# A change to a kernel

A Trainium2 kernel in raw Bass. Each change is traced through the code before it is run; then its result is given, and at the end why.

## The inputs

From the reference program:

~~~python
kernel_name = 'mk_decoder_preln_d4_seqx_r4_38baa7'
~~~

The reference program's inputs, by name, type and shape:

~~~text
x: float32 [16, 128, 256]
ctx_768: float32 [16, 128, 192]
L0_attn_Wq: float32 [256, 256]
L0_attn_bq: float32 [256]
L0_attn_Wk: float32 [256, 256]
L0_attn_bk: float32 [256]
L0_attn_Wv: float32 [256, 256]
L0_attn_bv: float32 [256]
L0_attn_Wo: float32 [256, 256]
L0_attn_bo: float32 [256]
L0_xattn_Wq: float32 [256, 256]
L0_xattn_bq: float32 [256]
L0_xattn_Wk: float32 [192, 256]
L0_xattn_bk: float32 [256]
L0_xattn_Wv: float32 [192, 256]
L0_xattn_bv: float32 [256]
L0_xattn_Wo: float32 [256, 256]
L0_xattn_bo: float32 [256]
L0_xattn_ln_gamma: float32 [256]
L0_xattn_ln_beta: float32 [256]
L0_ffn_Wr: float32 [256, 32]
L0_ffn_br: float32 [32]
L0_ffn_Wg_s: float32 [256, 128]
L0_ffn_bg_s: float32 [128]
L0_ffn_Wu_s: float32 [256, 128]
L0_ffn_bu_s: float32 [128]
L0_ffn_Wd_s: float32 [128, 256]
L0_ffn_bd_s: float32 [256]
L0_ffn_Wg: float32 [32, 256, 128]
L0_ffn_bg: float32 [32, 128]
L0_ffn_Wu: float32 [32, 256, 128]
L0_ffn_bu: float32 [32, 128]
L0_ffn_Wd: float32 [32, 128, 256]
L0_ffn_bd: float32 [32, 256]
L1_attn_W_q: float32 [256, 256]
L1_attn_W_k: float32 [256, 256]
L1_attn_W_v: float32 [256, 256]
L1_attn_W_o: float32 [256, 256]
L1_attn_centers: float32 [16, 64, 16]
L1_attn_log_scales: float32 [16, 64]
L1_attn_amplitudes: float32 [16, 64]
L1_xattn_Wq: float32 [256, 1024]
L1_xattn_Wk: float32 [192, 1024]
L1_xattn_Wv: float32 [192, 1024]
L1_xattn_Wo: float32 [1024, 256]
L1_xattn_bo: float32 [256]
L1_ffn_w_gate: float32 [1024, 256]
L1_ffn_w_up: float32 [1024, 256]
L1_ffn_w_down: float32 [256, 1024]
L2_attn_norm_w: float32 [256]
L2_attn_out_w_blk: float32 [256, 512]
L2_attn_out_b_blk: float32 [256]
L2_attn_f_in_w: float32 [1288, 256]
L2_attn_f_conv_w: float32 [768, 4]
L2_attn_f_conv_b: float32 [768]
L2_attn_f_dt_bias: float32 [8]
L2_attn_f_A_log: float32 [8]
L2_attn_f_D: float32 [8]
L2_attn_f_gnorm_w: float32 [512]
L2_attn_f_out_w: float32 [256, 512]
L2_attn_b_in_w: float32 [1288, 256]
L2_attn_b_conv_w: float32 [768, 4]
L2_attn_b_conv_b: float32 [768]
L2_attn_b_dt_bias: float32 [8]
L2_attn_b_A_log: float32 [8]
L2_attn_b_D: float32 [8]
L2_attn_b_gnorm_w: float32 [512]
L2_attn_b_out_w: float32 [256, 512]
L2_xattn_Wq: float32 [256, 512]
L2_xattn_Wk: float32 [192, 512]
L2_xattn_Wv: float32 [192, 512]
L2_xattn_Wout: float32 [512, 256]
L2_xattn_bout: float32 [256]
L2_ffn_Wg: float32 [256, 8]
L2_ffn_W1: float32 [8, 256, 512]
L2_ffn_W2: float32 [8, 512, 256]
L3_attn_proj_w: float32 [256, 256]
L3_attn_proj_b: float32 [256]
L3_attn_wq: float32 [16, 16, 16]
L3_attn_wk: float32 [16, 16, 16]
L3_xattn_Wq: float32 [256, 512]
L3_xattn_Wk: float32 [192, 512]
L3_xattn_Wv: float32 [192, 512]
L3_xattn_Wo: float32 [512, 256]
L3_xattn_bo: float32 [256]
L3_ffn_W_fc: float32 [1024, 256]
L3_ffn_b_fc: float32 [1024]
L3_ffn_A_fc: float32 [16, 256]
L3_ffn_B_fc: float32 [1024, 16]
L3_ffn_W_proj: float32 [256, 1024]
L3_ffn_b_proj: float32 [256]
L3_ffn_A_proj: float32 [16, 1024]
L3_ffn_B_proj: float32 [256, 16]
~~~

## The kernel

This version passes the check below. Parts that the changes do not touch are left out, as marked.

~~~python
from contextlib import ExitStack, contextmanager
import itertools
from itertools import count
import numpy as np
import concourse.bass as bass
from concourse import mybir
F32 = mybir.dt.float32
BF16 = mybir.dt.bfloat16
F32R = mybir.dt.float32r
I32 = mybir.dt.int32
ALU = mybir.AluOpType
ACT = mybir.ActivationFunctionType
AX = mybir.AxisListType
P = 128
BATCH, SEQ, DIM = 16, 128, 256
KD = DIM // P
CTX = 192
GROUP = 4
GROUPS = BATCH // GROUP
GT = GROUP * SEQ
TOKENS = BATCH * SEQ
PAD = 32
# ... lines 23 to 26 left out
def sl(i, n=P):
    return slice(i * n, (i + 1) * n)
# ... lines 29 to 31 left out
        self.turn = self.count = self.names = self.due = 0
        self.side, self.coming, self.issued, self.mine = "left", [], [0, 0], 1
# ... lines 34 to 37 left out
    k.turn = 1 - k.turn
# ... lines 39 to 93 left out
        self.engine, self.sem, self.count = engine, sem, 0
# ... lines 95 to 99 left out
    part = Part("load", "loaded")
    @part.sync
    def _(sp, s):
        for dst, src in pairs:
# ... lines 104 to 108 left out
    for dst, src in k.coming:
# ... lines 110 to 118 left out
    part = Part("land", "late")
    @part.sync
    def _(sp, s):
        for dst, src in late:
# ... lines 123 to 134 left out
    place, counts = [], {"act": 0, "dve": 0}
    for _, _, _, engine, _ in jobs:
        place.append((engine, counts[engine]))
        counts[engine] += 1
    part = Part(title, "product_ready act_took dve_took")
# ... lines 140 to 203 left out
def feature_jobs(dst, weights, source, rows, width, bias=None, n0=0):
# ... lines 205 to 222 left out
def row_stats(k, dve, link, source, measured):
    nc = k.nc
    for j in range(GROUP):
        last = nc.vector.bn_stats(k.stats[:, j, :], source(j))
    link(last)
    for j in range(GROUP):
        last = nc.vector.bn_aggr(k.moments[:, j, :], k.stats[:, j, :])
    link(last)
    link(nc.vector.tensor_scalar(k.rstd[:, :], k.moments[:, :, 1], LN_EPS, None, ALU.add))
    nc.vector.reciprocal(k.rstd[:, :], k.rstd[:, :]).then_inc(measured, 1)
# ... lines 233 to 235 left out
def norm_part(k, g, dst, banks=(0, 1), all_tokens=None):
    nc = k.nc
    part = Part("norm", "step measured rooted normed turned")
# ... lines 239 to 276 left out
def norm_phase(k, g, dst, all_tokens=None):
    side_by_side(k, (norm_part(k, g, dst, all_tokens=all_tokens), 1))
def sb(k, stack, name, shape, dtype=F32):
    k.names += 1
    return stack.enter_context(k.nc.sbuf_tensor(f"{name}_{k.names}", shape, dtype, side=k.side))
# ... lines 282 to 284 left out
    k.side = {"left": "right", "right": "left"}[mine]
    yield
    k.side = mine
# ... lines 288 to 318 left out
        side = sb(k, stack, "side", [P, 2])
# ... lines 320 to 322 left out
        xT = [k.xT, sb(k, stack, "xT", [P, KD, GT])]
# ... lines 324 to 367 left out
        def rows_of_x(g, j):
            return k.x[:, g * GROUP + j, :]
        slots = range(-GROUP - 1, BATCH + 2)
        reader = {"q": "act", "k": "act", "x": "act", "v": "dve"}
        order, taken_by, banks = {}, [], []
# ... lines 373 to 522 left out
                def normalise(g):
                    dve.wait_ge(s_["rooted"], g)
                    if g >= 2:
                        dve.wait_ge(s_["made"], order["x", g - 1, 1] + 1)
                    for j in range(GROUP):
                        v_.tensor_scalar(k.normed[:, j, :], rows_of_x(g, j), k.moments[:, j, 0:1], k.rstd[:, j:j + 1],
                                         ALU.subtract, ALU.mult).then_inc(s_["normed"], 1)
# ... lines 530 to 631 left out
def cross_attention(k, layer, heads, wo_name, bo_name, kept=None, ternary_ahead=False):
    nc = k.nc
    W = heads * 64
    T = W // P
# ... lines 636 to 654 left out
        xT = [k.xT, sb(k, stack, "xT", [P, KD, GT])]
# ... lines 656 to 670 left out
        def rows_of_x(g, j):
            return k.x[:, g * GROUP + j, :]
# ... lines 673 to 686 left out
        order = {("keys", 0, 0): 0, ("keys", 0, 1): 1} if kept is None else {}
# ... lines 688 to 872 left out
                def measure(g):
                    row_stats(k, dve, link, lambda j: rows_of_x(g, j), s_["measured"])
                def normalise(g):
                    dve.wait_ge(s_["rooted"], g + 1)
                    if g >= 1:
                        dve.wait_ge(s_["xturned"], KD * g)
                    for j in range(GROUP):
                        v_.tensor_scalar(k.normed[:, j, :], rows_of_x(g, j), k.moments[:, j, 0:1], k.rstd[:, j:j + 1],
                                         ALU.subtract, ALU.mult).then_inc(s_["normed"], 1)
# ... lines 882 to 935 left out
                def root(g):
                    act.wait_ge(s_["measured"], g + 1)
                    nc.scalar.activation(k.rstd[:, :], k.rstd[:, :], ACT.Sqrt).then_inc(s_["rooted"], 1)
                def take_x(g, kt):
                    act.wait_ge(s_["xturned"], KD * g + kt + 1)
                    bank = turned_bank(kt) if g in early else second_bank
                    nc.scalar.activation(xT[g % 2][:, kt, :], bank, ACT.Copy).then_inc(s_["x_took"], 1)
# ... lines 943 to 1017 left out
class Kept:
    JOBS = [(kind, g, i) for g in range(GROUPS) for kind in ("keys", "values") for i in range(2)]
# ... lines 1020 to 1023 left out
        self.keys, self.values = (nc.dram_tensor(f"{layer}_{m}", (GROUPS, P, 4 * 512), F32, kind="Internal").ap().rearrange(
            "g p (a n) -> g p a n", a=4) for m in ("keys", "values"))
        self.made, self.took = (stack.enter_context(nc.semaphore(f"{layer}_{m}")) for m in ("made", "took"))
        self.stored = [stack.enter_context(nc.semaphore(f"{layer}_stored{r}")) for r in range(ring)]
# ... lines 1028 to 1040 left out
        job, part = divmod(number, 3)
        kind, g, i = self.JOBS[job]
# ... lines 1043 to 1064 left out
        kind, g, i = self.JOBS[job]
        sp.wait_ge(self.took, job + 1)
        dst = (self.keys if kind == "keys" else self.values)[g][:, 2 * i:2 * i + 2, :]
# ... lines 1068 to 1074 left out
        self.flat = [w[:, :, :].rearrange("p a b -> p (a b)") for w in sources]
# ... lines 1076 to 1080 left out
def l0_xattn(k):
# ... lines 1082 to 1085 left out
    with ExitStack() as stack:
# ... lines 1087 to 1092 left out
        side = sb(k, stack, "side", [P, 2])
# ... lines 1094 to 1097 left out
        xT = [k.xT, sb(k, stack, "xT", [P, KD, GT])]
# ... lines 1099 to 1103 left out
        square, root, inverse = (sb(k, stack, m, [P, 4 * GROUP]) for m in ("square", "root", "inverse"))
# ... lines 1105 to 1123 left out
        def jobs_of(s):
            g, jj = group_of(s), step_of(s)
            first, second, late = (), (), []
            if in_group(g):
                if jj < 2:
                    first, second = ("qk", g, 2 * jj), ("qk", g, 2 * jj + 1)
                elif jj == 2:
                    first, second = ("v", g, 0), ("v", g, 1)
                else:
                    first, second = ("k", g, 0), ("k", g, 1)
# ... lines 1134 to 1143 left out
        order, taken_by, banks = {}, [], []
# ... lines 1145 to 1158 left out
        with phase(k, "attention", names) as (block, s_):
# ... lines 1160 to 1168 left out
            def _(pe):
# ... lines 1170 to 1217 left out
                def turn(b, r):
# ... lines 1219 to 1242 left out
                for s in slots:
                    first, second, late = jobs_of(s)
# ... lines 1245 to 1274 left out
            def _(dve):
# ... lines 1276 to 1356 left out
                def normalise(g):
                    if g >= 1:
                        dve.wait_ge(s_["made"], order["x", g - 1, 1] + 1)
                    for j in range(GROUP):
                        v_.tensor_scalar(k.normed[:, j, :], k.x[:, GROUP * g + j, :], k.moments[:, j, 0:1],
                                         inverse[:, 3 * GROUP + j:3 * GROUP + j + 1], ALU.subtract, ALU.mult).then_inc(s_["normed"], 1)
# ... lines 1363 to 1385 left out
                for s in slots:
                    first, second, late = jobs_of(s)
# ... lines 1388 to 1432 left out
            def _(act):
# ... lines 1434 to 1460 left out
                for s in slots:
                    first, second, late = jobs_of(s)
# ... lines 1463 to 1540 left out
def l0_ffn(k):
    nc = k.nc
    E, TOP, INNER = 32, 8, 128
# ... lines 1544 to 1556 left out
    with ExitStack() as stack:
# ... lines 1558 to 1561 left out
        before = sb(k, stack, "before", [P, P])
# ... lines 1563 to 1565 left out
        first = a + b + [(before[:, :], k.w["before"]), (inner[0][:, :], k.w["inner4"]), (inner[1][:, :], k.w["inner8"]),
# ... lines 1567 to 1577 left out
        xT = [k.xT, *(sb(k, stack, "xT", [P, KD, GT]) for _ in range(3))]
# ... lines 1579 to 1587 left out
        place = sb(k, stack, "place", [P, GROUP * TOP])
# ... lines 1589 to 1613 left out
        JOBS = (("x", 0, 0), ("x", 0, 1), ("route", 0), ("x", 1, 0), ("x", 1, 1), ("x", 2, 0), ("x", 2, 1),
# ... lines 1615 to 1654 left out
        with phase(k, "experts", names) as (block, s), ExitStack() as more:
            for r in range(4):
                s[f"wrote{r}"] = more.enter_context(nc.semaphore(f"experts_wrote{r}"))
# ... lines 1658 to 1716 left out
            def _(pe):
# ... lines 1718 to 1760 left out
                def turn(m):
# ... lines 1762 to 1764 left out
                    if m % BATCHED == 0:
# ... lines 1766 to 1768 left out
                        _, values = nc.values_load_multi_w_load_instructions(
# ... lines 1770 to 1821 left out
            def _(act):
                def root(i):
                    act.wait_ge(s["measured"], i - 1)
                    tiles = sl(i, GROUP)
                    nc.scalar.activation(rstd[:, tiles], rstd[:, tiles], ACT.Sqrt).then_inc(s["rooted"], 1)
# ... lines 1827 to 1868 left out
            def _(dve):
                v = nc.vector
                link = Link(dve, s["step"])
                def measure(i):
                    tiles, both = range(GROUP * i, GROUP * i + GROUP), sl(i, GROUP)
                    if i == 3:
                        dve.wait_ge(s["outered"], 1)
                    for t in tiles:
                        last = v.bn_stats(stats[:, t, :], k.x[:, t, :])
                    link(last)
                    for t in tiles:
                        last = v.bn_aggr(moments[:, t, :], stats[:, t, :])
                    link(last)
                    link(v.tensor_scalar(rstd[:, both], moments[:, both, 1], LN_EPS, None, ALU.add))
                    v.reciprocal(rstd[:, both], rstd[:, both]).then_inc(s["measured"], 1)
                def normalise(i):
                    dve.wait_ge(s["rooted"], i - 1)
                    for t in range(GROUP * i, GROUP * i + GROUP):
                        v.tensor_scalar(rows[:, t, :], k.x[:, t, :], moments[:, t, 0:1], rstd[:, t:t + 1], ALU.subtract, ALU.mult).then_inc(s["normed"], 1)
# ... lines 1888 to 1902 left out
                def mark(g):
                    T = SIZES[g]
# ... lines 1905 to 1932 left out
                def rank(g):
                    T = SIZES[g]
# ... lines 1935 to 1994 left out
                def combine(t, c):
                    if c == 0:
                        dve.wait_ge(k.gathered[t % 2], 16 * TOP * (t // 2 + 1))
                    last = v.scalar_tensor_tensor(k.x[:, t, :], rows[:, TOP * (t % 2) + c, :], share[:, t, c:c + 1], k.x[:, t, :], ALU.mult, ALU.add)
                    if c == TOP - 1:
                        last.then_inc(s["combined"], 1)
                    else:
                        link(last)
# ... lines 2003 to 2036 left out
def l2_ffn(k):
    nc = k.nc
    n = "L2_ffn_"
    E, INNER, TOP = 8, 512, TOKENS // 8
# ... lines 2041 to 2046 left out
    k.expert_back, k.tiles_back = back_dram, TILES
    with ExitStack() as stack:
# ... lines 2049 to 2051 left out
        same, earlier, before, inner, order = (sb(k, stack, m, [P, P]) for m in ("same", "earlier", "before", "inner", "order"))
# ... lines 2053 to 2055 left out
        first = a + kept.tables(stack) + [(dst[:], k.w[m]) for dst, m in constants] + [(starts[:, :, :], k.w["starts"])]
# ... lines 2057 to 2060 left out
        xT = sb(k, stack, "xT", [P, 2, 2, KD, P])
# ... lines 2062 to 2068 left out
        place = sb(k, stack, "place", [P, BATCH])
# ... lines 2070 to 2107 left out
        with phase(k, "route", names) as (block, s), ExitStack() as more:
# ... lines 2109 to 2135 left out
            def _(pe):
# ... lines 2137 to 2181 left out
                def turn(i):
# ... lines 2183 to 2259 left out
                    v.tensor_scalar(rows[:, t, :], k.x[:, t, :], moments[:, t, 0:1], rstd[:, t:t + 1], ALU.subtract, ALU.mult).then_inc(s["normed"], 1)
# ... lines 2261 to 2337 left out
def l3_ffn(k):
# ... lines 2339 to 2347 left out
    with ExitStack() as stack:
# ... lines 2349 to 2377 left out
        with phase(k, "feed", names) as (block, s):
# ... lines 2379 to 2387 left out
            def _(pe):
# ... lines 2389 to 2394 left out
                def turn(g):
# ... lines 2396 to 2491 left out
            def _(dve):
# ... lines 2493 to 2511 left out
                def measure(part):
                    tiles = measured_at[part]
                    for t in tiles:
                        last = v.bn_stats(stats[:, t, :], k.x[:, t, :])
                    link(last)
                    for t in tiles:
                        last = v.bn_aggr(moments[:, t, :], stats[:, t, :])
                    link(last)
                    these = slice(tiles[0], tiles[-1] + 1)
                    link(v.tensor_scalar(rstd[:, these], moments[:, these, 1], LN_EPS, None, ALU.add))
                    v.reciprocal(rstd[:, these], rstd[:, these]).then_inc(s["measured"], 1)
                def normalise(g):
                    dve.wait_ge(s["rooted"], min(g, 2) + 1)
                    if g >= 1:
                        dve.wait_ge(s["xturned"], g)
                    for j in range(GROUP):
                        t = g * GROUP + j
                        v.tensor_scalar(k.normed[:, j, :], k.x[:, t, :], moments[:, t, 0:1], rstd[:, t:t + 1],
                                        ALU.subtract, ALU.mult).then_inc(s["normed"], 1)
# ... lines 2531 to 2587 left out
            def _(act):
                def root(part):
                    tiles = slice(measured_at[part][0], measured_at[part][-1] + 1)
                    act.wait_ge(s["measured"], part + 1)
                    nc.scalar.activation(rstd[:, tiles], rstd[:, tiles], ACT.Sqrt).then_inc(s["rooted"], 1)
# ... lines 2593 to 2652 left out
def l1_attn(k):
    nc = k.nc
    H, D, C = 16, 16, 64
    PAIRS, T, R = H // 2, 2, 4
    VW, PW = D + 1, 2 * D
    n = "L1_attn_"
    yield []
    with ExitStack() as stack:
# ... lines 2661 to 2669 left out
        xT = k.xT
        qT, kT, q2, k2 = ([sb(k, stack, m, [P, T, GT]) for _ in range(2)] for m in ("qT", "kT", "q2", "k2"))
        values = [sb(k, stack, "values", [P, GROUP, H * VW + PAD - VW]) for _ in range(2)]
# ... lines 2673 to 2676 left out
        TOP, LAST = 8, BATCH - GROUP
# ... lines 2678 to 2706 left out
        JOBS = [w for g in SLOTS for w in slot_work(g) if w[0] != "round"]
# ... lines 2708 to 2717 left out
        with phase(k, "affinity", names) as (block, s):
# ... lines 2719 to 2726 left out
            def _(sp):
                for pairs, name in ((a, "wq_in"), (b, "wk_in"), (tables, "tables"), (c, "wv_in"), (d, "wo_in")):
                    for dst, src in pairs:
                        sp.dma_start(dst, src).then_inc(s[name], 16)
# ... lines 2731 to 2733 left out
            def _(pe):
# ... lines 2735 to 2742 left out
                def measure(work):
                    _, kind, g, t = work
                    at = ROUNDS.index(work)
                    if at:
                        round_done(pe, "exped", ROUNDS[at - 1])
                    pe.wait_ge(s["squared"], COPIES.index((kind, g, T - 1)) + 1)
                    if kind == "k":
                        for r in range(R):
                            every = shift_parts[:, R * t + r, :].unsqueeze(1).broadcast_to([P, GROUP, P])
                            nc.tensor.matmul(k.ps[:, r, :], ones[:, :], every, start=True, stop=False)
                    for part in range(2):
                        source = ((kT, k2) if kind == "k" else (qT, q2))[part][g % 2]
                        table = ((key_centers, key_where) if kind == "k" else (centers, where))[part]
                        if kind == "q":
                            for r in range(R):
                                rows = sl(r, PAD)
                                last = nc.tensor.matmul(k.ps[:, r, :], table[rows, t, :], source[rows, t, :], start=part == 0, stop=part == 1)
                        else:
                            for j in range(GROUP):
                                for r in range(R):
                                    rows = sl(r, PAD)
                                    last = nc.tensor.matmul(k.ps[:, r, sl(j)], source[rows, t, sl(j)], table[rows, t, :], start=False,
                                                            stop=part == 1 and j == GROUP - 1)
                    last.then_inc(s["rounds"], 1)
# ... lines 2767 to 2836 left out
            def _(act):
# ... lines 2838 to 2849 left out
                def take(job):
                    kind, g, i = job
                    job_made(act, job)
                    if kind == "x":
                        nc.scalar.activation(xT[:, i, :], bank(job), ACT.Copy).then_inc(s["act_took"], 1)
# ... lines 2855 to 2862 left out
                def root(g):
                    act.wait_ge(s["measured"], g + 1)
                    nc.scalar.activation(k.rstd[:, :], k.rstd[:, :], ACT.Sqrt).then_inc(s["rooted"], 1)
# ... lines 2866 to 2883 left out
            def _(dve):
# ... lines 2885 to 2928 left out
                def measure(g):
                    for j in range(GROUP):
                        last = v.bn_stats(k.stats[:, j, :], row(g, j))
                    link(last)
                    for j in range(GROUP):
                        last = v.bn_aggr(k.moments[:, j, :], k.stats[:, j, :])
                    link(last)
                    if g:
                        dve.wait_ge(s["rooted"], g)
                    link(v.tensor_scalar(k.rstd[:, :], k.moments[:, :, 1], LN_EPS, None, ALU.add))
                    v.reciprocal(k.rstd[:, :], k.rstd[:, :]).then_inc(s["measured"], 1)
                def norm(g):
                    dve.wait_ge(s["rooted"], g + 1)
# ... lines 2942 to 2970 left out
                def combine(i, c):
                    t = LAST + i
                    if c == 0:
                        dve.wait_ge(k.gathered[t % 2], 16 * TOP * (t // 2 + 1))
                    last = v.scalar_tensor_tensor(k.x[:, t, :], expert_rows[:, i % 2, c, :], k.last_share[:, i, c:c + 1], k.x[:, t, :], ALU.mult, ALU.add)
                    if c == TOP - 1:
                        last.then_inc(s["combined"], 1)
                    else:
                        link(last)
# ... lines 2980 to 2996 left out
                for g in SLOTS:
                    later = g + 2 if g + 2 in (0, 2, 3) else None
                    steps = [] if later is None else [norm, measure]
                    for work in slot_work(g):
# ... lines 3001 to 3004 left out
                        if work[0] == "round":
# ... lines 3006 to 3009 left out
                            if at == 2 * GROUP - 1:
                                dve.wait_ge(s["combined"], GROUP)
# ... lines 3012 to 3021 left out
            def _(pool):
                for t in range(2):
                    nc.gpsimd.memset(values[t][:, :, :], 1.0).then_inc(s["cleared"], 1)
                nc.gpsimd.memset(pooled[:, :, :, :], 0.0).then_inc(s["cleared"], 1)
                nc.gpsimd.memset(sums[:, :, :, :], 0.0).then_inc(s["cleared"], 1)
                for job in COPIES:
# ... lines 3028 to 3031 left out
                    for last in {3: (0, 1), 6: (2,), 7: (3,)}.get(COPIES.index(job), ()):
                        if last >= 2:
                            pool.wait_ge(s["combined"], last - 1)
# ... lines 3035 to 3037 left out
def l1_ffn(k):
# ... lines 3039 to 3046 left out
    with ExitStack() as stack:
# ... lines 3048 to 3065 left out
        flat = [w[:, :, :].rearrange("p a b -> p (a b)") for w in (wg, wu, wd)]
# ... lines 3067 to 3085 left out
        JOBS = [job for slot in range(-1, GROUPS + 1) for job in jobs_of(slot)]
# ... lines 3087 to 3095 left out
        with phase(k, "ternary", names) as (block, s):
# ... lines 3097 to 3102 left out
            def _(sp):
                for dst, src in c:
                    sp.dma_start(dst, src).then_inc(s["late_down"], 16)
                for dst, src in kept_tables:
                    sp.dma_start(dst, src).then_inc(s["late_context"], 16)
# ... lines 3108 to 3112 left out
            def _(pe):
                def context(slot):
                    if slot == 0:
                        pe.wait_ge(s["late_context"], 16 * len(kept_tables))
                    for job in kept_in(slot):
                        if job == 4 * slot:
                            first = JOBS.index(jobs_of(slot)[0])
# ... lines 3120 to 3191 left out
            def _(act):
                def root(g):
                    act.wait_ge(s["measured"], g + 1)
                    nc.scalar.activation(k.rstd[:, :], k.rstd[:, :], ACT.Sqrt).then_inc(s["rooted"], 1)
                def add_up(i, landed_, summed):
                    act.wait_ge(landed_, 16)
                    nc.scalar.activation(junk, flat[i], ACT.Abs, accum_out=size[:, i, 0:1]).then_inc(summed, 1)
# ... lines 3199 to 3230 left out
            def _(dve):
# ... lines 3232 to 3235 left out
                def make_ternary(i, spread):
# ... lines 3237 to 3240 left out
                    v.tensor_scalar(ternary[i][:, :], flat[i], -1.0, None, ALU.max).then_inc(s["ternary"], 1)
                def measure(g):
                    for j in range(GROUP):
                        last = v.bn_stats(k.stats[:, j, :], row(g, j))
                    link(last)
                    for j in range(GROUP):
                        last = v.bn_aggr(k.moments[:, j, :], k.stats[:, j, :])
                    link(last)
                    link(v.tensor_scalar(k.rstd[:, :], k.moments[:, :, 1], LN_EPS, None, ALU.add))
                    v.reciprocal(k.rstd[:, :], k.rstd[:, :]).then_inc(s["measured"], 1)
# ... lines 3251 to 3255 left out
                def norm(g):
                    dve.wait_ge(s["rooted"], g + 1)
# ... lines 3258 to 3327 left out
def l2_attn(k):
# ... lines 3329 to 3332 left out
    JOBS = CH + M
# ... lines 3334 to 3339 left out
    with ExitStack() as stack:
# ... lines 3341 to 3354 left out
        with ExitStack() as inner:
# ... lines 3356 to 3376 left out
            def _(dve, s):
# ... lines 3378 to 3388 left out
                v.reciprocal(roots[:, 1, :], roots[:, 1, :]).then_inc(s["measured"], 1)
# ... lines 3390 to 3400 left out
            def _(act, s):
                landed(k, act)
                for d in ways:
                    for kt in range(KD):
                        nc.scalar.activation(in_parts[d][0][:, kt, :], in_w[d][0][:, kt, 0:COLS - HEADS], ACT.Copy).then_inc(s["high"], 1)
                    if d == "f":
                        nc.scalar.activation(rate[:, :], rate[:, :], ACT.Exp).then_inc(s["exped"], 1)
                        act.wait_ge(s["measured"], 1)
# ... lines 3409 to 3429 left out
        normed = sb(k, stack, "normed", [P, GROUP, DIM])
# ... lines 3431 to 3453 left out
        with phase(k, "scan", names) as (block, s):
# ... lines 3455 to 3459 left out
            def _(pe):
# ... lines 3461 to 3531 left out
                def turn(u, j):
# ... lines 3533 to 3606 left out
            def _(act):
# ... lines 3608 to 3650 left out
                for u in range(-2, UNITS + 1):
# ... lines 3652 to 3667 left out
                    if g:
                        act.wait_ge(s["measured"], g)
                        nc.scalar.activation(roots[:, :, :], roots[:, :, :], ACT.Sqrt).then_inc(s["rooted"], 1)
# ... lines 3671 to 3684 left out
                    if g is not None:
                        for kt in range(KD):
                            act.wait_ge(s["turned_x"], KD * g + kt + 1)
                            nc.scalar.activation(k.xT[:, kt, :], k.ps[:, kt, :], ACT.Copy, scale=norm_w[:, kt:kt + 1]).then_inc(s["took_x"], 1)
# ... lines 3689 to 3725 left out
            def _(dve):
# ... lines 3727 to 3735 left out
                def tap(u, m):
# ... lines 3737 to 3739 left out
                    for number in range(TAPS - 1):
                        shift = TAPS - 1 - number
                        early, shifted = slice(0, SEQ - shift), slice(shift, SEQ)
# ... lines 3743 to 3748 left out
                def measure(g):
                    tiles = slice(GROUP * g, GROUP * g + GROUP)
                    for j in range(GROUP):
                        last = v.bn_stats(k.stats[:, j, :], k.x[:, GROUP * g + j, :])
                    link(last)
                    for j in range(GROUP):
                        last = v.bn_aggr(k.moments[:, j, :], k.stats[:, j, :])
                    link(last)
                    link(v.tensor_scalar(roots[:, 0, :], k.moments[:, :, 1], LN_EPS, None, ALU.add))
                    link(v.reciprocal(roots[:, 0, :], roots[:, 0, :]))
                    link(v.tensor_tensor(roots[:, 1, :], k.moments[:, :, 1], roots[:, 0, :], ALU.mult))
                    link(v.tensor_scalar(roots[:, 1, :], roots[:, 1, :], LN_EPS, None, ALU.add))
                    v.reciprocal(roots[:, 1, :], roots[:, 1, :]).then_inc(s["measured"], 1)
                def norm(g):
                    need(dve, "rooted", g)
# ... lines 3764 to 3773 left out
                def low_x(g):
                    dve.wait_ge(s["high_x"], KD * (g + 1))
                    v.tensor_tensor(x_parts[1][:, :, :], k.xT[:, :, :], x_parts[0][:, :, :].bitcast(F32), ALU.subtract).then_inc(s["low_x"], 1)
# ... lines 3777 to 3819 left out
                def skip(u, m):
                    dve.wait_ge(s["mixed"], M * u + m + 1)
                    v.scalar_tensor_tensor(y[u % 2][:, m, :], conved[u % 2][:, m, :], small[way(u), "D"][:, m:m + 1],
# ... lines 3823 to 3830 left out
                for u in range(-2, UNITS + 1):
# ... lines 3832 to 3837 left out
                    for m in range(CH):
# ... lines 3839 to 3844 left out
                        if m == 3 and normed_now:
                            measure(normed_now)
# ... lines 3847 to 3861 left out
def l3_attn(k):
    nc = k.nc
    H, D = 16, 16
    QT = TOKENS // P
    PAIRS, TILE = H // 2, P // 2
    Q_PARTS, K_PARTS, PLACES = (0, 0, 1), (0, 1, 0), (0, D, 2 * D + 2)
    DEEP = 3 * D + 2
    VW = D + 1
    CHUNK = 512
    CHUNKS = TOKENS // CHUNK
    n = "L3_attn_"
    parts_dram = nc.dram_tensor("parts", (4 * DIM, TOKENS), F32, kind="Internal").ap()
    zero_rows = nc.dram_tensor("zero_rows", (2 * TOKENS // DIM, DIM), F32, kind="Internal").ap()
    with ExitStack() as stack:
# ... lines 3876 to 3881 left out
        yield loads
        values = sb(k, stack, "values", [P, QT, H, VW])
        queries = [sb(k, stack, f"queries{i}", [P, TOKENS], F32R) for i in range(2)]
        keys = [sb(k, stack, f"keys{i}", [P, TOKENS], F32R) for i in range(2)]
        xT = [k.xT, *(sb(k, stack, f"xT{i}", [P, KD, GT]) for i in range(1, GROUPS))]
        with ExitStack() as inner:
# ... lines 3888 to 3895 stand in the diff
                    for r in range(4):
# ... lines 3897 to 3912 stand in the diff
                def _(pe):
                    def turn(g):
# ... lines 3915 to 3928 stand in the diff
                            pe.wait_ge(s["flat_took"], KD * g)
                        for m in range(KD):
                            for kt in range(KD):
                                last = nc.tensor.matmul(k.ps[:, 2 + m, :], wp[:, kt, sl(m)], xT[g][:, kt, :], start=kt == 0, stop=kt == KD - 1)
                            last.then_inc(s["flat_made"], 1)
                    def qk(g):
                        for i, (w, m) in enumerate((w, m) for w in (wq, wk) for m in range(KD)):
# ... lines 3936 to 3944 stand in the diff
                        if g + 1 < GROUPS:
                            turn(g + 1)
                        qk(g)
                @block.vector
                def _(dve):
                    link = Link(dve, s["step"])
                    v = nc.vector
                    def normalise(g):
                        dve.wait_ge(s["rooted"], g + 1)
                        if g >= 1:
                            dve.wait_ge(s["xturned"], g)
# ... lines 3956 to 3970 stand in the diff
                        for t in range(GROUP * g, GROUP * g + GROUP):
                            last = v.scalar_tensor_tensor(k.x[:, t, :], expert_rows[:, t, :], k.share_back[:, t:t + 1], k.x[:, t, :], ALU.mult, ALU.add)
# ... lines 3973 to 3991 stand in the diff
                        act.wait_ge(s["measured"], g + 1)
# ... lines 3993 to 3999 stand in the diff
                            if g >= 2:
                                act.wait_ge(s["qk_made"], 2 * KD * (g - 1))
                            nc.scalar.activation(flat[g % 2][:, m, :], k.ps[:, 2 + m, :], ACT.Identity,
                                                 bias=bp[:, m:m + 1]).then_inc(s["flat_took"], 1)
                    def split(g, i):
# ... lines 4005 to 4021 stand in the diff
                        pool.wait_ge(k.wrote[r], 16 * len(range(r, k.tiles_back, 4)))
# ... lines 4023 to 4033 stand in the diff
        TOTAL = UNITS * SPAN
        attn = sb(k, stack, "attn", [P, RING, CHUNK])
        head_values = sb(k, stack, "head_values", [P, 2, 2, QT, PAD])
        peaks = sb(k, stack, "peaks", [P, 2, 4, 2, CHUNKS])
        peak = sb(k, stack, "peak", [P, 2, 4, 2])
        peak_parts, peak_rows = (sb(k, stack, m, [P, 2, 4, 2, PAD]) for m in ("peak_parts", "peak_rows"))
        output = sb(k, stack, "output", [P, CHUNK])
        unturned = sb(k, stack, "unturned", [P, 4, 4, PAD])
        sums, fresh = sb(k, stack, "sums", [P, 4, 2, VW]), sb(k, stack, "fresh", [P, 4, 2, D])
# ... lines 4043 to 4059 left out
            for job in jobs:
                slot_of[job] = len(slot_of)
        def bank(job):
            return k.ps[:, slot_of[job] % SB, :]
        names = ("loaded0 loaded1 pool_step cleared fetched probed maxed peaked parted rows_turned raised scored read mixed outed "
# ... lines 4065 to 4073 stand in the diff
                        for side, (dst, order) in enumerate(((queries[pair % 2], Q_PARTS), (keys[pair % 2], K_PARTS))):
                            for place, part in zip(PLACES, order):
                                row0, to = (side * 2 + part) * DIM + (2 * pair + a) * D, TILE * a + place
                                sp.dma_start(dst[to:to + D, :].bitcast(F32), parts_dram[row0:row0 + D, :]).then_inc(loaded[pair % 2], 16)
                        to = TILE * a + 2 * D
                        sp.dma_start(queries[pair % 2][to:to + 2, :].bitcast(F32),
                                     zero_rows.rearrange("(r a) n -> r (a n)", r=2)).then_inc(loaded[pair % 2], 16)
            @block.tensor
            def _(pe):
# ... lines 4083 to 4087 left out
                def value(i):
                    if i >= SB:
                        pe.wait_ge(s["value_took"], i - SB + 1)
                    for o in range(2):
                        t = 2 * i + o
                        for kt in range(KD):
                            last = nc.tensor.matmul(k.ps[:, i % SB, sl(o, DIM)], xT[t // GROUP][:, kt, sl(t % GROUP)], wp[:, kt, :],
                                                    start=kt == 0, stop=kt == KD - 1)
                    last.then_inc(s["value_made"], 1)
                def score(n):
                    u, i = n // SPAN, n % SPAN
                    pair, c, kt, a = u // CHUNKS, u % CHUNKS, i // 2, i % 2
                    rows = slice(TILE * a, TILE * a + DEEP)
                    if i == 0:
                        pe.wait_ge(s["raised"], 8 * (u + 1))
                    slot_free(("score", n))
                    nc.tensor.matmul(bank(("score", n)), keys[pair % 2][rows, sl(kt)], queries[pair % 2][rows, sl(c, CHUNK)],
                                     start=True, stop=True).then_inc(s["scored"], 1)
                def probe(p):
# ... lines 4107 to 4113 stand in the diff
                                            start=True, stop=True)
                    if p % 2:
                        last.then_inc(s["probed"], 1)
                def mix(m, half):
                    u, part = m // 8, m % 8
                    columns = sl(half, CHUNK // 2)
# ... lines 4120 to 4155 left out
            def _(dve):
# ... lines 4157 to 4175 left out
                def divide(u):
                    dve.wait_ge(s["summed"], u + 1)
                    v.reciprocal(share[:, :, :].unsqueeze(3), sums[:, :, :, D:VW]).then_inc(s["shared"], 1)
# ... lines 4179 to 4190 left out
            def _(act):
# ... lines 4192 to 4196 left out
                def take_values(i):
                    act.wait_ge(s["value_made"], i + 1)
                    nc.scalar.activation(values[:, 2 * i:2 * i + 2, :, 0:D], k.ps[:, i % SB, :].rearrange("p (o h d) -> p o h d", o=2, d=D),
# ... lines 4200 to 4221 left out
            def _(pool):
# ... lines 4223 to 4225 left out
                def fetch(pair):
# ... lines 4227 to 4230 left out
                    g_.tensor_copy(head_values[:, pair % 2, :, :, 0:VW],
                                   values[:, :, sl(pair, 2), :].rearrange("p t a v -> p a t v")).then_inc(s["fetched"], 1)
# ... lines 4233 to 4235 left out
                    if r >= 2:
                        pool.wait_ge(s["rows_turned"], r - 1)
                    m, out = peak[:, r % 2, :, :], peak_parts[:, r % 2, :, :, :]
                    link(g_.tensor_copy(out[:, :, :, 0].bitcast(F32R), m))
                    g_.tensor_tensor(out[:, :, :, 1], m, out[:, :, :, 0], ALU.subtract).then_inc(s["parted"], 1)
                    done["parted"] += 1
# ... lines 4242 to 4248 stand in the diff
                    for a in range(2):
                        row0 = TILE * a + 2 * D
                        rows = queries[pair % 2][row0:row0 + 2, sl(c, CHUNK)].rearrange("p (b q t) -> p b q t", b=4, q=4)
                        for quarter in range(4):
                            g_.tensor_copy(rows[:, :, quarter, :], peak_rows[PAD * quarter:PAD * quarter + 2, r % 2, :, a, :]).then_inc(s["raised"], 1)
                    pool.wait_ge(s["raised"], 8 * (r + 1))
# ... lines 4255 to 4261 left out
                def add(u):
                    pair, c = u // CHUNKS, u % CHUNKS
                    pool.wait_ge(s["shared"], u + 1)
                    g_.tensor_tensor(fresh[:, :, :, :], sums[:, :, :, 0:D], share[:, :, :].unsqueeze(3).broadcast_to([P, 4, 2, D]),
                                     ALU.mult).then_inc(s["added"], 1)
                    pool.wait_ge(s["added"], 2 * u + 1)
                    x = k.x[:, sl(c, 4), sl(pair, 2 * D)].rearrange("p b (a d) -> p b a d", a=2)
                    g_.tensor_tensor(x, x, fresh[:, :, :, :], ALU.add).then_inc(s["added"], 1)
                    done["added"] += 2
                def add_bias(i):
                    pool.wait_ge(s["value_took"], i + 1)
                    whole = values[:, 2 * i:2 * i + 2, :, 0:D]
                    g_.tensor_tensor(whole, whole, bp_all[:, :].rearrange("p (h d) -> p h d", d=D).unsqueeze(1).broadcast_to([P, 2, H, D]),
# ... lines 4275 to 4281 left out
                for n in steps:
# ... lines 4283 to 4286 left out
                    if n > 0 and n % (CHUNKS * SPAN) == CHUNKS * SPAN - 16 and n // (CHUNKS * SPAN) + 1 < PAIRS:
# ... lines 4288 to 4292 left out
def lay_out_rest(i, w):
# ... lines 4294 to 4316 left out
    w["order"] = np.broadcast_to(np.repeat(np.arange(8, 0, -1, dtype=np.float32), BATCH), (P, P))
# ... lines 4318 to 4352 left out
    for number, d in enumerate("fb"):
# ... lines 4354 to 4358 left out
        w[m + "D"] = columns(np.repeat(i[m + "D"], 64))
# ... lines 4360 to 4383 left out
        k.side = ("left", "right")[i % 2]
        next(stage, None)
def first_loads(k):
    w = k.w
    x = w["x"].rearrange("b t d -> t b d")
    with phase(k, "load", "loaded") as (block, s):
        @block.sync
        def _(sp):
            first = [(k.x[:, 0:GROUP, :], x[:, 0:GROUP, :]), (k.ident[:, :], w["ident"]), (k.ones[:, :], w["ones"])]
            for dst, src in first:
                sp.dma_start(dst, src).then_inc(s["loaded"], 16)
# ... lines 4395 to 4397 left out
            sp.wait_ge(s["loaded"], 16 * len(first))
def build(nc, w, out):
    with ExitStack() as stack:
# ... lines 4401 to 4403 left out
        k.ps = stack.enter_context(nc.psum_tensor("ps", [P, 8, 512], F32))
        k.x = sb(k, stack, "x", [P, BATCH, DIM])
        k.ctxT = sb(k, stack, "ctxT", [P, 2, TOKENS])
# ... lines 4407 to 4414 left out
        k.xT = sb(k, stack, "xT", [P, KD, GT])
        k.normed = sb(k, stack, "normed", [P, GROUP, DIM])
# ... lines 4417 to 4425 left out
        k.wrote = [stack.enter_context(nc.semaphore(f"wrote{r}")) for r in range(4)]
        k.loaded = [stack.enter_context(nc.semaphore(f"tables_loaded{i}")) for i in range(2)]
# ... lines 4428 to 4440 left out
def wo_order(a, heads, width):
    per = P // width
    order = [(u // per * 4 + i) * per + u % per for u in range(heads // 4) for i in range(4)]
    return a.reshape(heads, width, -1)[order].reshape(heads * width, -1)
# ... lines 4445 to 4456 left out
    w["side"] = np.tile(np.repeat(np.eye(2, dtype=np.float32), 16, axis=0), (4, 1))
# ... lines 4458 to 4474 left out
~~~

## The check

Each version is built for the chip and then run in the instruction-level simulator with its race detector on. The run must end, and the outputs must be finite and agree with the reference within bounds. A version can fail by a data race, a semaphore race, a deadlock, NaN or inf, wrong values, a read of memory that it has not written, or a refusal by the build. The simulator fills memory that was never written with NaN and refuses most reads of bytes that still belong to an earlier tile. The race detector takes semaphore waits and drains, with what follows from them, as order. Queue order serves between TensorE's matmuls and transposes, except in the row-tile case below; on another engine it does not order a compute instruction's write after an earlier compute instruction's read, whatever the distance. It also counts as data races, when nothing orders them, two engines on one PSUM bank and 32-partition quadrant, reads included; two matmuls from different row tiles of one tiling mode into one bank and quadrant; and two Pool instructions in which different Q7 cores both read or both write the same 16 partitions, the cores being counted from each operand's start partition. A wait on an engine's compute instruction covers its earlier compute instructions. Most reads of SBUF or PSUM bytes last written under another tensor's name are refused, padding included.

## Change 1, to the kernel above

~~~diff
--- before.py
+++ after.py
@@ -3888,8 +3888,10 @@
             flat = [sb(k, inner, f"flat{i}", [P, KD, GT]) for i in range(2)]
             parts = [sb(k, inner, f"parts{i}", [P, 2, 2 * KD, GT], F32R) for i in range(2)]
             expert_rows = sb(k, inner, "expert_rows", [P, BATCH, DIM])
-            names = ("step measured rooted normed xturned x_act x_dve flat_made flat_took qk_made "
-                     "first second stored0 stored1 lined zeroed_rows combined")
+            names = ("step measured rooted normed xturned x_took flat_made flat_took qk_made "
+                     "first second stored0 stored1 lined key_lined zeroed_rows combined")
+            STORED = 16 * (4 * KD + 12)
+            lines = [slice(TILE * a + 2 * D, TILE * a + 2 * D + 2) for a in range(2)]
             with phase(k, "split", names) as (block, s):
                 @block.sync
                 def _(sp):
@@ -3897,16 +3899,25 @@
                         sp.wait_ge(k.wrote[r], 16 * len(range(r, k.tiles_back, 4)))
                     fetch_next(k, sp)
                     sp.dma_start(zero_rows[:, :], k.zeros[0:2 * TOKENS // DIM, :]).then_inc(s["zeroed_rows"], 16)
+                    sp.wait_ge(s["zeroed_rows"], 16)
+                    for line in lines:
+                        sp.dma_start(queries[0][line, :].bitcast(F32), zero_rows.rearrange("(r a) n -> r (a n)", r=2)).then_inc(s["lined"], 16)
                     for g in range(GROUPS):
+                        stored = s[f"stored{g % 2}"]
                         for part, ready in enumerate((s["first"], s["second"])):
                             for i in range(2 * KD):
                                 sp.wait_ge(ready, 2 * KD * g + i + 1)
+                                if i % KD == 0:
+                                    dst, order = ((queries[0], Q_PARTS), (keys[0], K_PARTS))[i // KD]
+                                    for place in (at for at, kind in zip(PLACES, order) if kind == part):
+                                        for a in range(2):
+                                            to = TILE * a + place
+                                            sp.dma_start(dst[to:to + D, sl(g, GT)].bitcast(F32), parts[g % 2][sl(a, D), part, i, :].bitcast(F32)).then_inc(stored, 16)
                                 row0 = ((i // KD) * 2 + part) * DIM + (i % KD) * P
-                                sp.dma_start(parts_dram[row0:row0 + P, sl(g, GT)],
-                                             parts[g % 2][:, part, i, :].bitcast(F32)).then_inc(s[f"stored{g % 2}"], 16)
+                                sp.dma_start(parts_dram[row0:row0 + P, sl(g, GT)], parts[g % 2][:, part, i, :].bitcast(F32)).then_inc(stored, 16)
                     for turn in range(2):
-                        sp.wait_ge(s[f"stored{turn}"], 16 * 2 * 2 * KD * GROUPS // 2)
-                    sp.wait_ge(s["zeroed_rows"], 16)
+                        sp.wait_ge(s[f"stored{turn}"], STORED * GROUPS // 2)
+                    sp.wait_ge(s["lined"], 16 * 2)
                 def rows_of_x(g, j):
                     return k.x[:, g * GROUP + j, :]
                 @block.tensor
@@ -3915,14 +3926,12 @@
                         for j in range(GROUP):
                             pe.wait_ge(s["normed"], g * GROUP + j + 1)
                             if j == 0 and g >= 1:
-                                pe.wait_ge(s["x_act"], g)
-                                pe.wait_ge(s["x_dve"], g)
+                                pe.wait_ge(s["x_took"], KD * g)
                             for kt in range(KD):
                                 last = nc.tensor.transpose(k.ps[:, kt, sl(j)], k.normed[:, j, sl(kt)], k.ident[:, :])
                         last.then_inc(s["xturned"], 1)
                     def project(g):
-                        pe.wait_ge(s["x_act"], g + 1)
-                        pe.wait_ge(s["x_dve"], g + 1)
+                        pe.wait_ge(s["x_took"], KD * (g + 1))
                         if g == 0:
                             landed(k, pe)
                         else:
@@ -3936,9 +3945,9 @@
                             if i < KD:
                                 pe.wait_ge(s["flat_took"], KD * g + m + 1)
                             at = 2 * KD * g + i
-                            if at >= 2:
-                                pe.wait_ge(s["second"], at - 1)
-                            nc.tensor.matmul(k.ps[:, 6 + i % 2, :], w[:, m, :], flat[g % 2][:, m, :], start=True, stop=True).then_inc(s["qk_made"], 1)
+                            if g >= 1:
+                                pe.wait_ge(s["second"], at - 2 * KD + 1)
+                            nc.tensor.matmul(k.ps[:, 4 + i, :], w[:, m, :], flat[g % 2][:, m, :], start=True, stop=True).then_inc(s["qk_made"], 1)
                     turn(0)
                     for g in range(GROUPS):
                         project(g)
@@ -3956,15 +3965,12 @@
                         for j in range(GROUP):
                             v.tensor_scalar(k.normed[:, j, :], rows_of_x(g, j), k.moments[:, j, 0:1], k.rstd[:, j:j + 1],
                                             ALU.subtract, ALU.mult).then_inc(s["normed"], 1)
-                    def take_x(g):
-                        dve.wait_ge(s["xturned"], g + 1)
-                        v.tensor_copy(xT[g][:, 1, :], k.ps[:, 1, :]).then_inc(s["x_dve"], 1)
                     def subtract(g, i):
                         at = 2 * KD * g + i
                         dve.wait_ge(s["first"], at + 1)
                         if g >= 2:
-                            dve.wait_ge(s[f"stored{g % 2}"], 16 * 2 * 2 * KD * (g // 2))
-                        v.tensor_tensor(parts[g % 2][:, 1, i, :], k.ps[:, 6 + i % 2, :], parts[g % 2][:, 0, i, :].bitcast(F32),
+                            dve.wait_ge(s[f"stored{g % 2}"], STORED * (g // 2))
+                        v.tensor_tensor(parts[g % 2][:, 1, i, :], k.ps[:, 4 + i, :], parts[g % 2][:, 0, i, :].bitcast(F32),
                                         ALU.subtract).then_inc(s["second"], 1)
                     def combine(g):
                         dve.wait_ge(k.gathered[2 + g], 16 * GROUP)
@@ -3973,19 +3979,19 @@
                         last.then_inc(s["combined"], 1)
                         dve.wait_ge(s["combined"], g + 1)
                     link(v.memset(values[:, :, :, :], 1.0))
-                    combine(0)
-                    row_stats(k, dve, link, lambda j: rows_of_x(0, j), s["measured"])
-                    normalise(0)
-                    take_x(0)
+                    def measure(g):
+                        combine(g)
+                        row_stats(k, dve, link, lambda j: rows_of_x(g, j), s["measured"])
+                    for g in range(2):
+                        measure(g)
+                        normalise(g)
                     for g in range(GROUPS):
-                        if g + 1 < GROUPS:
-                            combine(g + 1)
-                            row_stats(k, dve, link, lambda j: rows_of_x(g + 1, j), s["measured"])
-                            normalise(g + 1)
-                        if g + 1 < GROUPS:
-                            take_x(g + 1)
+                        if g + 2 < GROUPS:
+                            measure(g + 2)
                         for i in range(2 * KD):
                             subtract(g, i)
+                        if g + 2 < GROUPS:
+                            normalise(g + 2)
                 @block.scalar
                 def _(act):
                     def root(g):
@@ -3993,7 +3999,8 @@
                         nc.scalar.activation(k.rstd[:, :], k.rstd[:, :], ACT.Sqrt).then_inc(s["rooted"], 1)
                     def take_x(g):
                         act.wait_ge(s["xturned"], g + 1)
-                        nc.scalar.activation(xT[g][:, 0, :], k.ps[:, 0, :], ACT.Copy).then_inc(s["x_act"], 1)
+                        for kt in range(KD):
+                            nc.scalar.activation(xT[g][:, kt, :], k.ps[:, kt, :], ACT.Copy).then_inc(s["x_took"], 1)
                     def take_flat(g):
                         for m in range(KD):
                             act.wait_ge(s["flat_made"], KD * g + m + 1)
@@ -4005,17 +4012,27 @@
                         at = 2 * KD * g + i
                         act.wait_ge(s["qk_made"], at + 1)
                         if g >= 2:
-                            act.wait_ge(s[f"stored{g % 2}"], 16 * 2 * 2 * KD * (g // 2))
-                        nc.scalar.activation(parts[g % 2][:, 0, i, :], k.ps[:, 6 + i % 2, :], ACT.Copy).then_inc(s["first"], 1)
+                            act.wait_ge(s[f"stored{g % 2}"], STORED * (g // 2))
+                        nc.scalar.activation(parts[g % 2][:, 0, i, :], k.ps[:, 4 + i, :], ACT.Copy).then_inc(s["first"], 1)
+                    def key_lines(i):
+                        for line in lines:
+                            nc.scalar.activation(keys[i][line, :], values[line, :, :, :].rearrange("p t h v -> p (t h v)")[:, 0:TOKENS],
+                                                 ACT.Copy).then_inc(s["key_lined"], 1)
+                    act.wait_ge(s["step"], 1)
+                    key_lines(0)
                     root(0)
                     take_x(0)
+                    root(1)
                     for g in range(GROUPS):
                         take_flat(g)
                         if g + 1 < GROUPS:
-                            root(g + 1)
                             take_x(g + 1)
                         for i in range(2 * KD):
                             split(g, i)
+                        if g + 2 < GROUPS:
+                            root(g + 2)
+                    key_lines(1)
+                    act.wait_ge(s["key_lined"], 4)
                 @block.gpsimd
                 def _(pool):
                     for r in range(4):
@@ -4023,11 +4040,6 @@
                     for t in range(BATCH):
                         nc.gpsimd.indirect_dma_start(expert_rows[:, t, :], None, k.expert_back[:, :],
                                                      bass.IndirectOffsetOnAxis(k.place_back[:, t:t + 1], 0)).then_inc(k.gathered[2 + t // GROUP], 16)
-                    for i in range(2):
-                        for side in range(2):
-                            row0 = TILE * side + 2 * D
-                            nc.gpsimd.memset(keys[i][row0:row0 + 2, :].bitcast(F32), 1.0).then_inc(s["lined"], 1)
-                    pool.wait_ge(s["lined"], 4)
         RING, SPAN, LEAD = 16, 2 * QT, 48
         SB, PB = 3, 4
         UNITS = PAIRS * CHUNKS
@@ -4065,9 +4077,11 @@
                  "unturned summed shared added value_made value_took biased")
         with phase(k, "heads", names) as (block, s):
             loaded = [s[f"loaded{i}"] for i in range(2)]
+            def loads_of(pair):
+                return 16 * 14 * ((pair + 1) // 2)
             @block.sync
             def _(sp):
-                for pair in range(PAIRS):
+                for pair in range(1, PAIRS):
                     if pair >= 2:
                         sp.wait_ge(s["scored"], CHUNKS * SPAN * (pair - 1))
                     for a in range(2):
@@ -4107,7 +4121,8 @@
                     pair, t, c, a = p // (CHUNKS * SPAN), p // 8 % QT, p // 2 % 4, p % 2
                     rows = slice(TILE * a, TILE * a + DEEP)
                     if p % (CHUNKS * SPAN) == 0:
-                        pe.wait_ge(loaded[pair % 2], 16 * 14 * (pair // 2 + 1))
+                        if pair:
+                            pe.wait_ge(loaded[pair % 2], loads_of(pair))
                     if p >= PB and p % 2 == 0:
                         pe.wait_ge(s["maxed"], (p - PB) // 2 + 1)
                     last = nc.tensor.matmul(k.ps[:, SB + p % PB, :], queries[pair % 2][rows, sl(t)], keys[pair % 2][rows, sl(c, CHUNK)],
@@ -4242,7 +4257,8 @@
                 def lay_rows(r):
                     pair, c = r // CHUNKS, r % CHUNKS
                     pool.wait_ge(s["rows_turned"], r + 1)
-                    pool.wait_ge(loaded[pair % 2], 16 * 14 * (pair // 2 + 1))
+                    if pair:
+                        pool.wait_ge(loaded[pair % 2], loads_of(pair))
                     for name, count in done.items():
                         if count:
                             pool.wait_ge(s[name], count)
~~~

### Trace

**Step 1, inventory.**
- Names: `x_act`, `x_dve` become `x_took`; `key_lined`, `STORED` and `lines` (partitions 32–33 and 96–97) are new.
- SP: zero lines go to `queries[0]`, and pair 0's head rows go from `parts` to `queries[0]` and `keys[0]`. The final waits change.
- PE: waits on `x_took`; the q/k products use banks 4–7 instead of 6–7, with a new `second` wait.
- DVE: `take_x` is gone, `subtract` reads bank 4+i, and `measure` runs two groups ahead.
- ACT: takes both halves of x, writes `keys` lines from `values`, and moves the roots.
- Pool: its memsets of `keys` are gone.
- Heads: loads begin at pair 1, with counts from `loads_of`.

**Step 2, `STORED`.** Do the increments on `stored{g%2}` make 16·(4·KD+12) = 320 per group? Whole-block stores are 2 parts × 4 = 8. Direct copies happen at i = 0 (queries) and i = 2 (keys).
- Part 0: `Q_PARTS` (0,0,1) gives places 0 and 16, and `K_PARTS` (0,1,0) gives 0 and 34. With two values of a, that is 8.
- Part 1: place 34 and place 16, so 4.

The sum is 20 DMAs, 320. The last wait is `STORED * GROUPS // 2` = 640, the full total for each parity. At g=2 `split` and `subtract` wait for 320. Group 2's increments need `first` ≥ 9, which comes after ACT's own wait for 320. No partial completion can stand in.

**Step 3, data of pair 0.** The old load took DRAM row `(side*2+part)*DIM + a*D`. The store puts partition q of `parts[..., part, i]` at `((i//KD)*2+part)*DIM + q` for i%KD = 0, so partitions `sl(a, D)` are those rows. Destination rows are 64a + {0, 16, 34}, 16 each; the columns are `sl(g, GT)`, and four groups fill 2048. SP waits on `ready` for item i before the copy. Each row range 0–31 and 34–49 (plus 64) is written; rows 32–33 are left to the lines, so the DEEP = 50 rows that matmuls read are complete.

**Step 4, the lines.** `queries[0][line]` is copied from `zero_rows` after `sp.wait_ge(s["zeroed_rows"], 16)`, two DMAs, closed by `lined` ≥ 32. `keys[i][line]` comes from `values`, of which one partition holds 16·16·17 = 4352 elements, so 0:2048 is inside. ACT waits `step` ≥ 1; the first `link` is `v.memset(values, 1.0)`, so that value can only mean the memset. Nothing in this phase writes `values` again. Starts 32 and 96 are quadrant starts, and source and output share them. Both are SBUF with fp32-sized elements, and an ACT Copy into F32R is what `parts` already uses. Four increments match `key_lined` ≥ 4. ACT's partitions are disjoint from those of SP's copies into `keys[0]`.

**Step 5, freed storage.** Pool's old memsets stood after its waits on `k.wrote`; ACT's `key_lines(0)` waits only for the memset. Could a DMA of the previous stage still read bytes that are now `keys[0]`? SP's writes to `queries[0]` come after its own `wrote` waits. For `keys[0]`, the addresses depend on stage allocations left out here. The sides alternate per stage (`("left", "right")[i % 2]`), which puts the previous stage's sources at the other end, and `values` was already filled without such a wait. The printed lines show no overlap, though they do not exclude one. This remains a residual risk.

**Step 6, banks 4–7.** `qk(0)` has no wait on `second`; banks 4–7 have no earlier user in the phase, since x uses 0–1 and flat uses 2–3. For g=1, i=0, at = 4 and the wait is `second` ≥ 1, which is the subtraction of at=0 in the same bank 4. At g=3, i=3, at = 15 and the wait is 12, item 11. ACT's read of that bank precedes `first`, and DVE's subtraction follows it, so neither reader meets the other or PE.

**Step 7, banks 0–1 and xT.** `turn(g)` waits `x_took` ≥ 2g before j=0, both copies of g−1. `take_x` waits `xturned` ≥ g+1, given by the last transpose. `project(g)` waits 2(g+1). The bank conflict question closes on these.

**Step 8, DVE's reuse of statistics.** Queue order does not order writes after reads, so what separates `normalise(0)`'s reads of `moments` from `measure(1)`'s writes? `combine(1)` ends with `dve.wait_ge(s["combined"], g + 1)`, on an instruction later than `normalise(0)`, so it covers it. The same wait covers `normalise(1)` before `measure(2)`. `rstd`: `measure(2)` writes it after `normalise(1)` waited `rooted` ≥ 2, so the root is finished. `normed`: `normalise(g)` waits `xturned` ≥ g, and with one buffer that frees the previous group. Moving `take_x` off DVE removed no order that is still needed.

**Step 9, deadlock.**
- DVE: measure 0, normalise 0 (needs root 0), measure 1, normalise 1 (root 1, xturned 1), measure 2, subtract 0, normalise 2 (root 2, xturned 2).
- ACT: root 0, take_x 0, root 1, flat 0, take_x 1, split 0, root 2.
- PE: turn 0, project 0, turn 1, qk 0, project 1, turn 2, qk 1.

Root 1 needs measure 1, which follows normalise 0 and waits for Pool's gathers. Take_x 1 needs turn 1, fed by normalise 1. Split 0 needs qk 0, which follows turn 1. Root 2 needs measure 2, issued before subtract 0. Then turn 2 gets normalise 2, take_x 2 follows, then split 1, subtract 1 and root 3, and normalise 3 feeds turn 3 in trip 2. In trip 2 split waits `stored0` ≥ 320, which needs only subtract 0. In the last trip no root or normalise remains. There is no cycle.

**Step 10, flat and landed weights.** `flat[g%2]` keeps its `qk_made` ≥ 4(g−1) wait, and bank 2+m keeps `flat_took`. `landed(k, pe)` remains at g=0.

**Step 11, heads.** Each load set is 2·(6+1) = 14 DMAs. `loads_of(1)` = 224 on `loaded1`; pair 2 gives 224 on `loaded0`, its first set; pair 3 gives 448, pair 4 gives 448, pair 7 gives 896 for sets 1, 3, 5, 7. The SP reload of `queries[0]` at pair 2 waits for all scores of pair 0. Pair 0 needs no wait in the phase because `stored`, `lined` and `key_lined` were waited for before the split phase closed. The `parts_dram` and `zero_rows` reads also follow those waits on SP.

**Step 12, forecast.** No fault was followed to an end. The riskiest new access is ACT's early write to `keys[0][line]`: its source is closed by `act.wait_ge(s["step"], 1)`, while its storage rests on the placement in step 5. If it fails, a data race there is likeliest. The forecast is a pass.

Verdict before the run: it passes the check (chance of passing: 78 in 100).

### Result

The version failed with a data race.

~~~text
RaceCondition: Single-core race (core 0)
WRITE(keys0_325) without proper synchronization with prior op READ(tile_out_318) that updates wrote2 to 96, but this WRITE only waited on wrote2 >= 80. The prior op is SDMA packets on HWDGE queue of SP (qSPDynamicHW) engines 0,1,2,3,4,5,6,7,8,9,10,11,12,13,14,15 (#655 on engine 0).
Prior Instruction I-31424 :  SP DMACopy wait:S[experts_taken]>=23 out=[dt.float32@back_rows_set+720896:[[256, 128], [1, 256]]] in=[dt.float32@tile_out_318_set+512:[[1024, 128], [1, 256]]] queue=qSPDynamicHW mode=Copy oob_is_err=True cce_op=AluOpType.bypass single_packet=False ant_dge_precooked=True  update:S[wrote2]+=16
Current Instruction I-34069 : ACT Activation wait:S[split13_step]>=1 out=[dt.float32r@keys0_325_set+65536:[[2048, 2], [1, 2048]]] in=[dt.float32@values_322_set+139264:[[4352, 2], [1, 2048]], 0, 1, 0] func=ActivationFunctionType.Copy  update:S[split13_key_lined]++1
~~~

## Trying a fix

Step 5 names this fault. ACT's write I-34069 to `keys0_325`, from `key_lines(0)`, has only `wrote2` >= 80 behind it, while SP's DMA I-31424 reading `tile_out_318` raises `wrote2` to 96. ACT needs the four full `k.wrote` waits that preceded Pool's old memsets.

~~~diff
--- before.py
+++ after.py
@@ -4020,4 +4020,6 @@
                                                  ACT.Copy).then_inc(s["key_lined"], 1)
                     act.wait_ge(s["step"], 1)
+                    for r in range(4):
+                        act.wait_ge(k.wrote[r], 16 * len(range(r, k.tiles_back, 4)))
                     key_lines(0)
                     root(0)
~~~

The four waits cover every store of the previous stage, so the reads of `tile_out_318` end before ACT writes either `keys` buffer. SP waits for the same counts, and the stores depend on nothing in this phase, so no cycle is added. The remaining risk is another early access in left-out storage that the first message hid; the counts of steps 2, 6 and 11 hold, so that risk is modest. Chance of passing: 86 in 100.

The patched version passed the check.

The pass confirms that the missing `k.wrote` order was the fault and that no other finding stood behind it; the patched version was not run on a chip. It cures the fault and gives up only the overlap of `key_lines(0)` with the last stores. `key_lines(1)` followed the same totals before the patch too, by way of `root(0)`. The forecast's "cover every store of the previous stage" and "the stores depend on nothing in this phase" rest on left-out lines. No run tested the four waits singly.

## Why change 1 failed

A compute instruction may write storage that passes from one tile to another only once its engine is ordered after the completion of each DMA that still reads it, here by a wait for the full completion count. Before the change Pool filled these rows behind its loop of `k.wrote` waits. On ACT, `act.wait_ge(s["step"], 1)` marks only DVE's memset of `values`.

The Trainium skill's DMA page states that only the full increment shows completion, since the SDMA engines of one DMA finish independently. On a chip a slow store could therefore send the new ones out in place of its tile; the harm is real but depends on timing.

The trace in hindsight. Step 5 asked the right question and left it as a residual risk, on grounds that do not support a pass. The alternation of sides, which it took to put the previous stage's sources at the other end, does not keep `keys0_325` clear of `tile_out_318`, since the message has the write to `keys0_325` race with a read of that tile. The alternation `("left", "right")[i % 2]` and the filling of `values` without such a wait do not show that `keys[0]` is clear of the old tiles: `values` is a different allocation, made before `queries` and `keys`.

The printed code pointed the other way. SP and Pool both wait for the `k.wrote` totals at the head of this phase, so stores of the previous stage could still be in flight. `key_lines(0)` had no wait on `k.wrote`, nor on anything that Pool or SP signals after theirs. `root(0)` has one by way of `measured`, but it comes later. The patched version puts the totals on ACT itself.

Step 12 then named this write as the riskiest access and still forecast a pass at 78.

To carry over. When a fill of freshly allocated storage moves to another engine, list the waits the old writer stood behind and find each on the new engine, cross-stage DMA completion totals above all. A wait on SP or Pool orders nothing on ACT unless ACT waits for something that follows it.
